# A change to a kernel

A Trainium2 kernel in raw Bass. Each change is traced through the code before it is run; then its result is given, and at the end why.

## The inputs

From the reference program:

~~~python
kernel_name = 'mk_xattn_ffn_d1_seqx_r4_c2f571'
~~~

The reference program's inputs, by name, type and shape:

~~~text
x: float32 [8, 512, 512]
ctx_2048: float32 [8, 64, 512]
itok_Sx4_0_63: int32 [512, 4]
L0_xattn_desc_router: float32 [64, 512]
L0_xattn_W_q: float32 [512, 512]
L0_xattn_b_q: float32 [512]
L0_ffn_Wg: float32 [8, 512]
L0_ffn_W1: float32 [1792, 512]
L0_ffn_W2: float32 [512, 1792]
L0_ffn_W3: float32 [1792, 512]
L0_ffn_A1: float32 [8, 32, 512]
L0_ffn_B1: float32 [8, 1792, 32]
L0_ffn_A2: float32 [8, 32, 1792]
L0_ffn_B2: float32 [8, 512, 32]
L0_ffn_A3: float32 [8, 32, 512]
L0_ffn_B3: float32 [8, 1792, 32]
~~~

## The kernel

This version passes the check below. Parts that the changes do not touch are left out, as marked.

~~~python
import concourse.bass as bass
from concourse import mybir
from contextlib import ExitStack
P = 128
B, S, H, F = 8, 512, 512, 1792
N, TOK = 64, 4
E, R = 8, 32
ER = E * R
KC = H // P
TT = S // P
FC = F // P
AC = ER // P
GROUPS = FC // 2
UPC = 2 * KC * P + 2 * AC * P
DNC = H + ER
WCOLS = UPC + DNC
LORA = 2 * KC * P
SELR = 32
EPS = 1e-5
FAR = 3.0e38
SCALE = float(H) ** -0.5
f32 = mybir.dt.float32
# ... lines 23 to 25 left out
ALU = mybir.AluOpType
ACT = mybir.ActivationFunctionType
def build_front(nc, io, scratch, keep):
    w_scr, x1_scr, xt_scr, sel_scr = scratch
    A13h, A13l, B2h, B2l, xt_raw, xt_hi, xt_lo = keep
    with ExitStack() as ctx:
        def sb(name, shape, dt=f32):
            return ctx.enter_context(nc.sbuf_tensor(name, shape, dt))
        def sem(name):
            return ctx.enter_context(nc.semaphore(name))
# ... lines 36 to 53 left out
        score_w = sb("score_w", [P, KC, N])
        score_b = sb("score_b", [1, N])
        w_nat = [sb(f"w_nat{j}", [P, WCOLS]) for j in range(2)]
        w_t = [sb(f"w_t{j}", [P, WCOLS]) for j in range(2)]
        x_in = sb("x_in", [P, 2, TT, H])
        ctx_in = sb("ctx_in", [N, H])
        x1 = sb("x1", [P, TT, H])
# ... lines 61 to 76 left out
        def bank(name):
            return ctx.enter_context(nc.psum_tensor(name, [P, 512], f32))
        pt = [bank(f"pt{i}") for i in range(5)]
# ... lines 80 to 87 left out
        sw_done = sem("sw_done")
        nat_in = [sem(f"nat_in{j}") for j in range(2)]
        wt_ready = sem("wt_ready")
        wt_done = sem("wt_done")
        ws_out = [sem(f"ws_out{j}") for j in range(2)]
        ws_wrap = sem("ws_wrap")
        x_loaded, ctx_loaded = sem("x_loaded"), sem("ctx_loaded")
# ... lines 95 to 113 left out
        NAT = [("W1", 0, H), ("W3", H, H), ("B1", 2 * H, ER), ("B3", 2 * H + ER, ER),
               ("W2", 2 * H + 2 * ER, H), ("A2", 3 * H + 2 * ER, ER)]
        NATS = 16 * len(NAT)
# ... lines 117 to 134 left out
        def _(sp):
            for dst, src in (
                (desc_nat[:, :], io["desc"]),
                (wq_nat[:, :, :], io["W_q"].rearrange("(k p) d -> p k d", p=P)),
                (bq_nat[:, :], io["b_q"].rearrange("(k p) -> k p", p=P)),
                (tok_i[:, :, :], io["tok"].rearrange("(i p) k -> p i k", p=P)),
            ):
                sp.dma_start(dst, src).then_inc(att_in, 16)
            for dst, src in (
                (a_nat[:, 0, :, :], io["A1"].rearrange("e r h -> (e r) h").rearrange("(a p) h -> p a h", p=P)),
                (a_nat[:, 1, :, :], io["A3"].rearrange("e r h -> (e r) h").rearrange("(a p) h -> p a h", p=P)),
                (b2_nat[:, 0, :, :], io["B2"][:, 0:P, :].rearrange("e p r -> p e r")),
                (b2_nat[:, 1, :, :], io["B2"][:, P:2 * P, :].rearrange("e p r -> p e r")),
                (b2_nat[:, 2, :, :], io["B2"][:, 2 * P:3 * P, :].rearrange("e p r -> p e r")),
                (b2_nat[:, 3, :, :], io["B2"][:, 3 * P:4 * P, :].rearrange("e p r -> p e r")),
                (wg_nat[:, :], io["Wg"]),
            ):
                sp.dma_start(dst, src).then_inc(small_in, 16)
            for j in range(2):
                nat_loads(sp, j, j * P)
            def val(x):
                return x if isinstance(x, int) else sp.snap(x)
            def store_rows(b):
                need, dst = val(TT * b + TT), xt_scr[val(b), :, :, :]
                sp.wait_ge(xt_done_b, need)
                sp.dma_start(dst, xtb[:, :, :]).then_inc(xt_out, 16)
            def store_table(b):
                need, dst = val(b + 2), sel_scr[val(b), :, :]
                sp.wait_ge(selt_done, need)
                sp.dma_start(dst, sel_t[:, :]).then_inc(sel_out, 16)
            with sp.Fori(0, GROUPS - 1) as i:
                store_rows(i)
                for j in range(2):
                    at, need = val(2 * P * i + (2 + j) * P), val(10 * i + (5 * j + 5))
                    sp.wait_ge(wt_ready, need)
                    nat_loads(sp, j, at)
                store_table(i)
            sp.wait_ge(xt_out, 16 + 16)
            sp.dma_start(xt_raw[:, :, :], xt_scr[0, :, :, :]).then_inc(first_in, 16)
            store_rows(GROUPS - 1)
            sp.wait_ge(ws_out[0], 16 * GROUPS + 16)
            sp.dma_start(w_scr[FC, :, :], w_scr[0, :, :]).then_inc(ws_wrap, 16)
            store_table(GROUPS - 1)
            store_rows(B - 1)
            store_table(B - 1)
        @block.gpsimd
        def _(pool):
            xr = io["x"].rearrange("b (i p) h -> b p i h", p=P)
            pool.dma_start(x_in[:, 0, :, :], xr[0, :, :, :]).then_inc(x_loaded, 16)
            pool.memset(ident[:, :], 0.0).then_inc(consts, 1)
            pool.wait_ge(consts, 1)
            pool.affine_select(out=ident[:, :], in_=ident[:, :], compare_op=ALU.not_equal, fill=1.0,
                               base=0, pattern=[[-1, P]], channel_multiplier=1).then_inc(consts, 1)
            pool.memset(ones_row[:, :], 1.0).then_inc(consts, 1)
            pool.memset(sel[:, :, :], 0.0).then_inc(consts, 1)
            pool.memset(wd[:, :, :], 0.0).then_inc(consts, 1)
            pool.iota(iota_set[:, :], pattern=[[1, N]], base=0, channel_multiplier=0,
                      allow_small_or_imprecise_dtypes=True).then_inc(consts, 1)
            pool.iota(iota_exp[:, :], pattern=[[1, E]], base=0, channel_multiplier=0,
                      allow_small_or_imprecise_dtypes=True).then_inc(consts, 1)
            pool.dma_start(ctx_in[:, :], io["ctx"][0, :, :]).then_inc(ctx_loaded, 16)
            pool.wait_ge(x_loaded, 16)
            pool.dma_start(x_in[:, 1, :, :], xr[1, :, :, :]).then_inc(x_loaded, 16)
            def val(x):
                return x if isinstance(x, int) else pool.snap(x)
            def after_a(b, ctx_next, x_next):
                need, need_x = val(TT * b + TT), val(16 * b + 32)
                slot, nxt, nxt2 = val(b & 1), val(b + 1), val(b + 2)
                pool.wait_ge(x1_done, need)
                pool.dma_start(x1_scr[b, :, :, :], x1[:, :, :]).then_inc(x1_out, 16)
                if ctx_next:
                    pool.dma_start(ctx_in[:, :], io["ctx"][nxt, :, :]).then_inc(ctx_loaded, 16)
                if x_next:
                    pool.wait_ge(x_loaded, need_x)
                    pool.dma_start(x_in[:, slot, :, :], xr[nxt2, :, :, :]).then_inc(x_loaded, 16)
            after_a(0, True, True)
            with pool.Fori(1, B - 2) as b:
                after_a(b, True, True)
            after_a(B - 2, True, False)
            after_a(B - 1, False, False)
            for s, n in ((x1_out, B), (xt_out, B + 1), (sel_out, B + 1), (ws_wrap, 1), (ws_out[0], GROUPS + 1),
                         (ws_out[1], GROUPS + 1)):
                pool.wait_ge(s, 16 * n)
        @block.tensor
        def _(pe):
            pe.wait_ge(consts, 7)
            pe.wait_ge(att_in, 16 * 4)
            for k in range(KC):
                pe.transpose(pt[4][:, k * N:(k + 1) * N], desc_nat[:, k * P:(k + 1) * P], ident[0:N, 0:N])
            pe.transpose(pt[4][:, KC * N:KC * N + KC], bq_nat[:, :], ident[0:KC, 0:KC]).then_inc(desc_ready, 1)
            pe.wait_ge(desc_done, 1)
            for d in range(KC):
# ... lines 227 to 234 left out
            def small_a():
                pe.wait_ge(small_in, 16 * 7)
                for bk in range(4):
                    m, half = bk // 2, bk % 2
                    for kk in range(2):
                        for a in range(AC):
                            k = 2 * half + kk
                            mm = pe.transpose(pt[bk][:, kk * ER + a * P:kk * ER + (a + 1) * P],
                                              a_nat[:, m, a, k * P:(k + 1) * P], ident[:, :])
                    mm.then_inc(small_t, 1)
# ... lines 245 to 268 left out
            def rows_a(b):
                for i in range(TT):
                    pe.wait_ge(xn_a, TT * b + (i + 1))
                    for k in range(KC):
                        mm = pe.transpose(pt[i][:, k * P:(k + 1) * P], xna[:, i, k * P:(k + 1) * P], ident[:, :])
                    mm.then_inc(xt_ready_a, 1)
            def rows_b(b):
                for i in range(TT):
                    pe.wait_ge(xn_b, TT * b + (i + 1))
                    for k in range(KC):
                        mm = pe.transpose(pt[i][:, k * P:(k + 1) * P], xnb[:, i, k * P:(k + 1) * P], ident[:, :])
                    mm.then_inc(xt_ready_b, 1)
            def scores(b):
                for i in range(TT):
                    pe.wait_ge(xt_done_a, TT * b + (i + 1))
                    for k in range(KC):
                        pe.matmul(p_sc[:, i * N:(i + 1) * N], xta[:, k, i * P:(i + 1) * P], score_w[:, k, :],
                                  start=(k == 0), stop=False)
                    mm = pe.matmul(p_sc[:, i * N:(i + 1) * N], ones_row[:, :], score_b[:, :], start=False, stop=True)
                mm.then_inc(sc_ready, 1)
            def logits(b):
                pe.wait_ge(selt_done, b + 1)
                for i in range(TT):
                    pe.wait_ge(xt_done_b, TT * b + (i + 1))
                    for k in range(KC):
                        mm = pe.matmul(p_lg[:, i * E:(i + 1) * E], xtb[:, k, i * P:(i + 1) * P], wg_t[:, k, :],
                                       start=(k == 0), stop=(k == KC - 1))
                mm.then_inc(lg_ready, 1)
            def table(b):
                for i in range(TT):
                    mm = pe.transpose(p_lg[0:SELR, i * P:(i + 1) * P], sel[:, i, :], ident[:, :])
                mm.then_inc(selt_ready, 1)
            def weights(b):
                for i in range(TT):
                    mm = pe.transpose(p_sc[:, i * P:(i + 1) * P], wd[:, i, :], ident[:, :])
                mm.then_inc(wdt_ready, 1)
# ... lines 305 to 345 left out
        def _(act):
            def small_hi_part(bk):
                act.wait_ge(small_t, bk + 1)
                if bk < 4:
                    dst = A13h[:, bk // 2, 2 * (bk % 2):2 * (bk % 2) + 2, :].rearrange("p k c -> p (k c)")
                else:
                    dst = B2h[:, bk - 4, :]
                act.activation(dst, pt[bk % 4][:, :], ACT.Copy).then_inc(small_hi, 1)
            def chunk(i, j):
                act.wait_ge(ws_out[j], 16 * i + 16)
                for t in range(5):
                    act.wait_ge(wt_ready, 10 * i + (5 * j + t + 1))
                    lo, hi = 512 * t, min(512 * (t + 1), WCOLS)
                    act.activation(w_t[j][:, lo:hi], pt[t][:, 0:hi - lo], ACT.Copy).then_inc(wt_done, 1)
                act.wait_ge(wt_done, 10 * i + (5 * j + 5))
                act.dma_start(w_scr[2 * i + j, :, :], w_t[j][:, :]).then_inc(ws_out[j], 16)
            def root(b, norm, ve, sd):
                act.wait_ge(ve, b + 1)
                act.activation(norm[3][:, :, 0], norm[2][:, :, 0], ACT.Sqrt).then_inc(sd, 1)
            def take(b, dst, ready, done):
                for i in range(TT):
                    act.wait_ge(ready, TT * b + (i + 1))
                    act.activation(dst[:, :, i * P:(i + 1) * P], pt[i][:, :].rearrange("p (k t) -> p k t", k=KC),
                                   ACT.Copy).then_inc(done, 1)
            def expo(b, best, gap, eg, scale):
                act.wait_ge(gap, b + 1)
                act.activation(best[3][:, :, 0], best[2][:, :, 0], ACT.Exp, scale=scale).then_inc(eg, 1)
            def take_table(b):
                act.wait_ge(sel_out, 16 * b + 16)
                act.wait_ge(selt_ready, b + 1)
                act.activation(sel_t[:, :], p_lg[0:SELR, :], ACT.Copy).then_inc(selt_done, 1)
            def take_weights(b):
                act.wait_ge(wdt_ready, b + 1)
                act.activation(wd_t[:, :], p_sc[0:N, :], ACT.Copy).then_inc(wdt_done, 1)
            def rows_in_b(b):
                act.wait_ge(xt_out, 16 * b + 16)
                take(b, xtb, xt_ready_b, xt_done_b)
# ... lines 383 to 415 left out
        def _(v):
# ... lines 417 to 419 left out
            def counter(s, base):
                count = [0]
                def link(ins, carrier=None):
                    count[0] += 1
                    ins.then_inc(s, 1)
                    v.wait_ge(s, base + count[0])
                    if carrier is not None:
                        v.tensor_copy(carrier_cells[:, carrier:carrier + 1], credit[:, 0:1])
                return link, count
            def small_lo_part(bk):
                v.wait_ge(small_hi, bk + 1)
                if bk < 4:
                    at = (slice(None), bk // 2, slice(2 * (bk % 2), 2 * (bk % 2) + 2), slice(None))
                    h, lo = A13h[at].rearrange("p k c -> p (k c)"), A13l[at].rearrange("p k c -> p (k c)")
                else:
                    h, lo = B2h[:, bk - 4, :], B2l[:, bk - 4, :]
                v.tensor_tensor(lo, pt[bk % 4][:, :], h.bitcast(f32), ALU.subtract).then_inc(small_lo, 1)
# ... lines 437 to 448 left out
            ORDER_N, ORDER_A, ORDER_B = 2 + 5, 1 + 6 + 1, 1 + 6
# ... lines 450 to 486 left out
            def softmax_two(b, best, order_s, per, at, eg):
                e, den, w = best[3], best[4], best[5]
                link, count = counter(order_s, per * b + at)
                v.wait_ge(eg, b + 1)
                link(v.tensor_scalar(den[:, :, 0], e[:, :, 0], 1.0, None, ALU.add))
                link(v.reciprocal(w[:, :, 0], den[:, :, 0]))
                link(v.tensor_tensor(w[:, :, 1], e[:, :, 0], w[:, :, 0], ALU.mult))
                return at + count[0]
            def x_of(b):
                return x_in[:, b & 1, :, :] if isinstance(b, int) else x_in[:, v.snap(b & 1), :, :]
            def stats_a(b):
                v.wait_ge(x_loaded, 16 * b + 16)
                stats(b, x_of(b), norm_a, norm_order_a, ve_a)
            def stats_b(b):
                v.wait_ge(x1_done, TT * b + TT)
                stats(b, x1, norm_b, norm_order_b, ve_b)
            def normalise_a(b):
                normalise(b, x_of(b), xna, norm_a, norm_order_a, sd_a, xn_a)
            def normalise_b(b):
                normalise(b, x1, xnb, norm_b, norm_order_b, sd_b, xn_b)
            def best_sets(b):
                v.wait_ge(sc_ready, b + 1)
                link, count = counter(order_a, ORDER_A * b)
                link(v.tensor_tensor(sc[:, :, :], p_sc[:, 0:TT * N].rearrange("p (i n) -> p i n", i=TT),
                                     penalty[:, :, :], ALU.add), carrier=2)
                two_best(b, sc, iota_set, N, best_a, bidx_a, order_a, ORDER_A, 1, gap_a,
                         oh[:, 0, :, :], oh[:, 1, :, :])
            def best_experts(b):
                v.wait_ge(lg_ready, b + 1)
                link, count = counter(order_b, ORDER_B * b)
                link(v.tensor_copy(lg[:, :, :], p_lg[:, 0:TT * E].rearrange("p (i n) -> p i n", i=TT)), carrier=3)
                two_best(b, lg, iota_exp, E, best_b, bidx_b, order_b, ORDER_B, 1, gap_b,
                         sel[:, :, 0:E], sel[:, :, E:2 * E])
            def mixture_weights(b):
                at = softmax_two(b, best_a, order_a, ORDER_A, 1 + 3, eg_a)
                link, count = counter(order_a, ORDER_A * b + at)
                for s in range(2):
                    ins = v.tensor_tensor(oh[:, s, :, :], oh[:, s, :, :],
                                          best_a[5][:, :, s:s + 1].to_broadcast([P, TT, N]), ALU.mult)
                link(ins)
                v.tensor_tensor(wd[:, :, 0:N], oh[:, 0, :, :], oh[:, 1, :, :], ALU.add).then_inc(wd_done, 1)
                assert at + 1 == ORDER_A
            def routing_table(b):
                at = softmax_two(b, best_b, order_b, ORDER_B, 1 + 3, eg_b)
                v.tensor_tensor(sel[:, :, 2 * E:3 * E], sel[:, :, E:2 * E], sel[:, :, 0:E], ALU.subtract)
                v.tensor_copy(sel[:, :, 3 * E:3 * E + 2], best_b[5][:, :, :]).then_inc(sel_done, 1)
                assert at == ORDER_B
            def residual(b):
                if not isinstance(b, int) or b:
                    v.wait_ge(x1_out, 16 * b)
                x = x_of(b)
                for i in range(TT):
                    v.wait_ge(mix_ready, TT * b + (i + 1))
                    v.tensor_tensor(x1[:, i, :], (p_mix, pt[4])[i % 2][:, :], x[:, i, :], ALU.add)\
                     .then_inc(x1_done, 1)
            stats_a(0)
            v.wait_ge(desc_ready, 1)
            v.tensor_copy(desc_t[:, :, :], pt[4][:, 0:KC * N].rearrange("p (k n) -> p k n", k=KC))
            v.tensor_copy(bq_col[:, :], pt[4][:, KC * N:KC * N + KC]).then_inc(desc_done, 1)
            normalise_a(0)
            allowed_sets()
# ... lines 548 to 557 left out
            v.wait_ge(small_t, 7)
            v.tensor_copy(wg_t[:, :, :], pt[2][:, 0:KC * E].rearrange("p (k n) -> p k n", k=KC)).then_inc(small_lo, 1)
            stats_a(1)
            normalise_a(1)
            stats_b(0)
            normalise_b(0)
            def turn(b, last):
                best_sets(b)
                if not last:
                    stats_a(b + 1)
                mixture_weights(b)
                best_experts(b - 1)
                residual(b)
                if not last:
                    normalise_a(b + 1)
# ... lines 573 to 584 left out
def build_ffn(nc, out, scratch, keep):
    w_scr, x1_scr, xt_scr, sel_scr = scratch
    A13h, A13l, B2h, B2l, xt_raw, xt_hi, xt_lo = keep
    with ExitStack() as ctx:
        def sb(name, shape, dt=f32):
            return ctx.enter_context(nc.sbuf_tensor(name, shape, dt))
        def sem(name):
            return ctx.enter_context(nc.semaphore(name))
        def pair(name, shape, dt=f32):
            return [sb(f"{name}{j}", shape, dt) for j in range(2)]
        up_raw, dn_raw = pair("up_raw", [P, UPC]), pair("dn_raw", [P, DNC])
        up_hi, up_lo = pair("up_hi", [P, UPC], f32r), pair("up_lo", [P, UPC], f32r)
        dn_hi, dn_lo = pair("dn_hi", [P, DNC], f32r), pair("dn_lo", [P, DNC], f32r)
        am_hi = sb("am_hi", [P, 2, 2, AC, S], f32r)
        am_lo = sb("am_lo", [P, 2, 2, AC, S], f32r)
        mask_a = sb("mask_a", [P, 2, AC, S])
# ... lines 601 to 605 left out
        s_hi, s_lo = pair("s_hi", [P, S], f32r), pair("s_lo", [P, S], f32r)
# ... lines 607 to 610 left out
        x1p = [ctx.enter_context(nc.psum_tensor(f"x1p{j}", [P, S], f32)) for j in range(2)]
        x3p = [ctx.enter_context(nc.psum_tensor(f"x3p{j}", [P, S], f32)) for j in range(2)]
        dp = [ctx.enter_context(nc.psum_tensor(f"dp{i}", [P, 512], f32)) for i in range(4)]
        up_in = [sem(f"up_in{j}") for j in range(2)]
        dn_in = [sem(f"dn_in{j}") for j in range(2)]
        up_hi_done = [sem(f"up_hi_done{j}") for j in range(2)]
        dn_hi_done = [sem(f"dn_hi_done{j}") for j in range(2)]
        up_ready = [sem(f"up_ready{j}") for j in range(2)]
        dn_ready = [sem(f"dn_ready{j}") for j in range(2)]
        xt_in, xt_hi_done, xt_ready = sem("xt_in"), sem("xt_hi_done"), sem("xt_ready")
        rw_in, mask_a_in, mask_g_in, acc_in = sem("rw_in"), sem("mask_a_in"), sem("mask_g_in"), sem("acc_in")
        dp_ready, dp_free = sem("dp_ready"), sem("dp_free")
        ah_done, al_done = sem("ah_done"), sem("al_done")
        am0, am1 = sem("am0"), sem("am1")
        x1a, x3a, x1b, x3b = sem("x1a"), sem("x3a"), sem("x1b"), sem("x3b")
        silu0, silu1 = sem("silu0"), sem("silu1")
        p_done, q_done, s_done = sem("p_done"), sem("q_done"), sem("s_done")
        ph, sh, sl = sem("ph"), sem("sh"), sem("sl")
        g_done, gh, gl = sem("g_done"), sem("gh"), sem("gl")
# ... lines 630 to 632 left out
        DPB = 8 * GROUPS + 4
        def dp_base(b, g, last=False):
            late = isinstance(g, int) and g == GROUPS - 1 and not last
            return b * DPB + g * 8 + (8 if late else 4)
        def blocks(eng, body):
            with eng.Fori(0, B - 1) as b:
                body(b, False)
            body(B - 1, True)
        def pairs_of_chunks(eng, group, b, last):
            group(b, 0, last)
            with eng.Fori(1, GROUPS - 1) as g:
                group(b, g, last)
            group(b, GROUPS - 1, last)
        @block.sync
        def _(sp):
            def val(x):
                return x if isinstance(x, int) else sp.snap(x)
            def load(sem_free, need, dst, src, sem_in):
                need = val(need)
                sp.wait_ge(sem_free, need)
                sp.dma_start(dst, src).then_inc(sem_in, 16)
            def load_masks(dst, which, b, sem_in):
                for s, m in enumerate(which):
                    for e in range(E):
                        a, r0 = e // (P // R), (e % (P // R)) * R
                        sp.dma_start(dst[r0:r0 + R, s, a, :], sel_scr[b, m * E + e, :].partition_broadcast(R))\
                          .then_inc(sem_in, 16)
            def load_rw(b):
                for s in range(2):
                    sp.dma_start(rw[:, s, :], sel_scr[b, 3 * E + s, :].partition_broadcast(P)).then_inc(rw_in, 16)
            def group(b, g):
                q1 = val(b * GROUPS + g + 1)
                load(up_ready[1], q1, up_raw[1][:, :], w_scr[val(2 * g + 1), :, 0:UPC], up_in[1])
                for j in range(2):
                    load(dn_ready[j], q1, dn_raw[j][:, :], w_scr[val(2 * g + j), :, UPC:WCOLS], dn_in[j])
                load(up_ready[0], q1, up_raw[0][:, :], w_scr[val(2 * g + 2), :, 0:UPC], up_in[0])
            def body(b, last):
                group(b, 0)
                need = val(AC * b + 1)
                sp.wait_ge(gl, need)
                load_masks(mask_g, (1, 2), b, mask_g_in)
                load(y_out, 16 * b + 16, acc[:, :, :], x1_scr[b, :, :, :], acc_in)
                if not last:
                    load(xt_ready, KC * b + (KC + 1), xt_raw[:, :, :], xt_scr[val(b + 1), :, :, :], xt_in)
                    need0, need1 = val(2 * AC * b + 2 * AC), val(2 * AC * b + (2 * AC + 1))
                    nxt = val(b + 1)
                    sp.wait_ge(am0, need0)
                    sp.wait_ge(am1, need1)
                    load_masks(mask_a, (0, 2), nxt, mask_a_in)
                with sp.Fori(1, GROUPS) as g:
                    group(b, g)
                if not last:
                    nxt = val(b + 1)
                    need = val(FC * b + (FC + 2))
                    sp.wait_ge(q_done, need)
                    load_rw(nxt)
            sp.dma_start(up_raw[0][:, :], w_scr[0, :, 0:UPC]).then_inc(up_in[0], 16)
            load_masks(mask_a, (0, 2), 0, mask_a_in)
            load_rw(0)
            blocks(sp, body)
        @block.gpsimd
        def _(pool):
            def up_split(j, n):
                pool.wait_ge(up_hi_done[j], n)
                pool.tensor_tensor(up_lo[j][:, :], up_raw[j][:, :], up_hi[j][:, :].bitcast(f32), ALU.subtract)\
                    .then_inc(up_ready[j], 1)
            def dn_split(j, n):
                pool.wait_ge(dn_hi_done[j], n)
                pool.tensor_tensor(dn_lo[j][:, :], dn_raw[j][:, :], dn_hi[j][:, :].bitcast(f32), ALU.subtract)\
                    .then_inc(dn_ready[j], 1)
            def masked(b):
                pool.wait_ge(mask_a_in, 32 * E * (b + 1))
                for t in range(2 * AC):
                    m, a = t // AC, t % AC
                    pool.wait_ge(al_done, b * 2 * AC + (t + 1))
                    for dst, src in ((am_hi, gate0), (am_lo, gate1)):
                        ins = pool.tensor_tensor(dst[:, m, 1, a, :], src[t % 2][:, :], mask_a[:, 1, a, :], ALU.mult)
                    ins.then_inc(am1, 1)
            def body(b, last):
                with pool.Fori(0, GROUPS) as g:
                    q = b * GROUPS + g
                    up_split(1, q + 1)
                    up_split(0, q + 2)
                    dn_split(0, q + 1)
                    dn_split(1, q + 1)
                if not last:
                    masked(b + 1)
            up_split(0, 1)
            masked(0)
            blocks(pool, body)
        @block.scalar
        def _(act):
            def up_split(j, n):
                act.wait_ge(up_in[j], 16 * n)
                act.activation(up_hi[j][:, :], up_raw[j][:, :], ACT.Copy).then_inc(up_hi_done[j], 1)
            def dn_split(j, n):
                act.wait_ge(dn_in[j], 16 * n)
                act.activation(dn_hi[j][:, :], dn_raw[j][:, :], ACT.Copy).then_inc(dn_hi_done[j], 1)
            def xt_split(b):
                act.wait_ge(xt_in, 16 * b)
                for k in range(KC):
                    act.activation(xt_hi[:, k, :], xt_raw[:, k, :], ACT.Copy).then_inc(xt_hi_done, 1)
            def a_split(b, at):
                for t in range(2 * AC):
                    act.wait_ge(dp_ready, at + (t + 1))
                    if t >= 2:
                        act.wait_ge(am0, b * 2 * AC + (t - 1))
                        act.wait_ge(am1, b * 2 * AC + t)
                    act.activation(gate0[t % 2][:, :].bitcast(f32r), dp[t][:, :], ACT.Copy).then_inc(ah_done, 1)
            def group(b, g, last):
                q = b * GROUPS + g
                n = q * 2
                final = isinstance(g, int) and g == GROUPS - 1
                for j in range(2):
                    act.wait_ge(x1a, n + (j + 1))
                    act.activation(gate0[j][:, :], x1p[j][:, :], ACT.Silu).then_inc(silu0, 1)
                    if j == 0:
                        up_split(1, q + 1)
                    elif final and not last:
                        act.wait_ge(x3a, n + 2)
                        xt_split(b + 1)
                    act.wait_ge(x1b, n + (j + 1))
                    act.activation(gate1[j][:, :], x1p[j][:, :], ACT.Silu).then_inc(silu1, 1)
                    if j == 0:
                        act.wait_ge(dp_ready, b * DPB + g * 8 + 4)
                    act.wait_ge(p_done, n + (j + 1))
                    act.activation(p_hi[j][:, :], pq[j][:, :], ACT.Copy).then_inc(ph, 1)
                    act.wait_ge(s_done, n + (j + 1))
                    act.activation(s_hi[j][:, :], sq[j][:, :], ACT.Copy).then_inc(sh, 1)
                    if j == 0:
                        up_split(0, q + 2)
                        dn_split(0, q + 1)
                        dn_split(1, q + 1)
            def body(b, last):
                act.wait_ge(am1, 2 * AC * b + (2 * AC + 1))
                pairs_of_chunks(act, group, b, last)
                if not last:
                    a_split(b + 1, b * DPB + (DPB - 8))
                for a in range(AC):
                    act.wait_ge(g_done, b * AC + (a + 1))
                    act.activation(g_hi[a][:, :], g_acc[:, 0, a, :], ACT.Copy).then_inc(gh, 1)
                act.wait_ge(dp_free, dp_base(b, GROUPS - 1, last) + 12)
                act.dma_start(out[b, :, :].rearrange("(i p) h -> p i h", p=P), acc[:, :, :]).then_inc(y_out, 16)
            up_split(0, 1)
            a_split(0, 0)
            blocks(act, body)
            act.wait_ge(y_out, 16 * B + 16)
        @block.vector
        def _(v):
            for x, (s, n) in enumerate(((dp_free, 4), (silu1, 2), (q_done, 2), (up_ready[1], 1), (dn_ready[0], 1),
                                        (dn_ready[1], 1), (gl, 1), (xt_ready, KC + 1), (am1, 1),
                                        (xt_hi_done, KC), (y_out, 16))):
                v.memset(credit[:, x:x + 1], 0.0).then_inc(s, n)
            def zero_g():
                v.memset(g_acc[:, :, :, :], 0.0).then_inc(g_zero, 1)
            def xt_split(b):
                for k in range(KC):
                    v.wait_ge(xt_hi_done, b * KC + (k + 1))
                    v.tensor_tensor(xt_lo[:, k, :], xt_raw[:, k, :], xt_hi[:, k, :].bitcast(f32), ALU.subtract)\
                     .then_inc(xt_ready, 1)
            def masked(b):
                v.wait_ge(mask_a_in, 32 * E * (b + 1))
                for t in range(2 * AC):
                    m, a = t // AC, t % AC
                    v.wait_ge(ah_done, b * 2 * AC + (t + 1))
                    v.tensor_tensor(gate1[t % 2][:, :].bitcast(f32r), dp[t][:, :], gate0[t % 2][:, :], ALU.subtract)\
                     .then_inc(dp_free, 1)
                    v.tensor_tensor(am_hi[:, m, 0, a, :], gate0[t % 2][:, :], mask_a[:, 0, a, :], ALU.mult)\
                     .then_inc(al_done, 1)
                    v.wait_ge(al_done, b * 2 * AC + (t + 1))
                    v.tensor_tensor(am_lo[:, m, 0, a, :], gate1[t % 2][:, :], mask_a[:, 0, a, :], ALU.mult)\
                     .then_inc(am0, 1)
            def g_adds(at):
                for t in range(2 * AC):
                    v.wait_ge(dp_ready, at + (t + 1))
                    to = g_acc[:, t // AC, t % AC, :]
                    v.tensor_tensor(to, dp[t][:, :], to, ALU.add).then_inc(dp_free, 1)
            def out_adds(at):
                for i in range(TT):
                    v.wait_ge(dp_ready, at + (2 * AC + i + 1))
                    v.tensor_tensor(acc[:, i, :], dp[i][:, :], acc[:, i, :], ALU.add).then_inc(dp_free, 1)
            def group(b, g, last):
                n = b * FC + g * 2
                final = isinstance(g, int) and g == GROUPS - 1
                for j in range(2):
                    v.wait_ge(silu0, n + (j + 1))
                    v.tensor_tensor(gate0[j][:, :], gate0[j][:, :], rw[:, 0, :], ALU.mult).then_inc(gate, 1)
                    v.wait_ge(gate, n * 2 + (2 * j + 1))
                    v.wait_ge(x3a, n + (j + 1))
                    v.tensor_tensor(pq[j][:, :], x3p[j][:, :], gate0[j][:, :], ALU.mult).then_inc(p_done, 1)
                    if j == 0 and not (isinstance(g, int) and g == 0):
                        v.wait_ge(g_zero, b + 1)
                        v.wait_ge(acc_in, 16 * (b + 1))
                        g_adds(b * DPB + g * 8 - 4)
                        out_adds(b * DPB + g * 8 - 4)
                    if j == 1 and final and not last:
                        xt_split(b + 1)
                    v.wait_ge(silu1, n + (j + 3))
                    v.tensor_tensor(gate1[j][:, :], gate1[j][:, :], rw[:, 1, :], ALU.mult).then_inc(gate, 1)
                    v.wait_ge(gate, n * 2 + (2 * j + 2))
                    v.wait_ge(x3b, n + (j + 1))
                    v.tensor_tensor(sq[j][:, :], x3p[j][:, :], gate1[j][:, :], ALU.mult).then_inc(q_done, 1)
                    v.wait_ge(q_done, n + (j + 3))
                    v.tensor_tensor(sq[j][:, :], sq[j][:, :], pq[j][:, :], ALU.add).then_inc(s_done, 1)
                    v.wait_ge(ph, n + (j + 1))
                    v.tensor_tensor(p_lo[j][:, :], pq[j][:, :], p_hi[j][:, :].bitcast(f32), ALU.subtract)
                    v.wait_ge(sh, n + (j + 1))
                    v.tensor_tensor(s_lo[j][:, :], sq[j][:, :], s_hi[j][:, :].bitcast(f32), ALU.subtract)\
                     .then_inc(sl, 1)
            def body(b, last):
                v.wait_ge(rw_in, 32 * (b + 1))
                pairs_of_chunks(v, group, b, last)
                if not last:
                    masked(b + 1)
                at = dp_base(b, GROUPS - 1, last)
                g_adds(at)
                v.wait_ge(mask_g_in, 32 * E * (b + 1))
                v.wait_ge(dp_free, at + 8)
                for a in range(AC):
                    v.tensor_tensor(g_acc[:, 0, a, :], g_acc[:, 0, a, :], mask_g[:, 0, a, :], ALU.mult)
                    v.tensor_tensor(g_acc[:, 1, a, :], g_acc[:, 1, a, :], mask_g[:, 1, a, :], ALU.mult)\
                     .then_inc(g_prod, 1)
                for a in range(AC):
                    v.wait_ge(g_prod, b * AC + (a + 1))
                    v.tensor_tensor(g_acc[:, 0, a, :], g_acc[:, 0, a, :], g_acc[:, 1, a, :], ALU.subtract)\
                     .then_inc(g_done, 1)
                for a in range(AC):
                    v.wait_ge(gh, b * AC + (a + 1))
                    v.tensor_tensor(g_lo[a][:, :], g_acc[:, 0, a, :], g_hi[a][:, :].bitcast(f32), ALU.subtract)\
                     .then_inc(gl, 1)
                out_adds(at)
                if not last:
                    v.wait_ge(gl, AC * b + (AC + 1))
                    zero_g()
            zero_g()
# ... lines 868 to 870 left out
        def _(pe):
            def product(dst, operands, start, stop):
                for x, (lh, ll, rh, rl) in enumerate(operands):
                    for y, (lhs, rhs) in enumerate(((lh, rh), (lh, rl), (ll, rh))):
                        mm = pe.matmul(dst, lhs, rhs, start=start and x == 0 and y == 0,
                                       stop=stop and x == len(operands) - 1 and y == 2, skip_group_check=True)
                return mm
            def base(j, m):
                at = m * KC * P
                return [(up_hi[j][:, at + k * P:at + (k + 1) * P], up_lo[j][:, at + k * P:at + (k + 1) * P],
                         xt_hi[:, k, :], xt_lo[:, k, :]) for k in range(KC)]
            def lora(j, m, s):
                at = LORA + m * AC * P
                return [(up_hi[j][:, at + a * P:at + (a + 1) * P], up_lo[j][:, at + a * P:at + (a + 1) * P],
                         am_hi[:, m, s, a, :], am_lo[:, m, s, a, :]) for a in range(AC)]
            def a_tiles(b, at):
                for t in range(2 * AC):
                    m, a = t // AC, t % AC
                    pe.wait_ge(dp_free, at + (t + 1))
                    c = slice(a * P, (a + 1) * P)
                    for k in range(KC):
                        if t == 0:
                            pe.wait_ge(xt_ready, b * KC + (k + 2))
                        mm = product(dp[t][:, :], [(A13h[:, m, k, c], A13l[:, m, k, c], xt_hi[:, k, :],
                                                    xt_lo[:, k, :])], k == 0, k == KC - 1)
                    mm.then_inc(dp_ready, 1)
            def down(b, g, at, finish=False):
                q = b * GROUPS + g
                for j in range(2):
                    pe.wait_ge(dn_ready[j], q + 2)
                pe.wait_ge(sl, q * 2 + 2)
                for t in range(2 * AC):
                    pe.wait_ge(dp_free, at + (t + 1))
                    c = slice(H + (t % AC) * P, H + (t % AC + 1) * P)
                    hi, lo = (s_hi, s_lo) if t < AC else (p_hi, p_lo)
                    product(dp[t][:, :], [(dn_hi[j][:, c], dn_lo[j][:, c], hi[j][:, :], lo[j][:, :])
                                          for j in range(2)], True, True).then_inc(dp_ready, 1)
                for i in range(TT):
                    pe.wait_ge(dp_free, at + (2 * AC + i + 1))
                    c = slice(i * P, (i + 1) * P)
                    mm = product(dp[i][:, :], [(s_hi[j][:, c], s_lo[j][:, c], dn_hi[j][:, 0:H], dn_lo[j][:, 0:H])
                                               for j in range(2)], True, not finish)
                    if not finish:
                        mm.then_inc(dp_ready, 1)
                if finish:
                    pe.wait_ge(gl, AC * b + (AC + 1))
                    for i in range(TT):
                        c = slice(i * P, (i + 1) * P)
                        product(dp[i][:, :], [(g_hi[a][:, c], g_lo[a][:, c], B2h[:, a, :], B2l[:, a, :])
                                              for a in range(AC)], False, True).then_inc(dp_ready, 1)
            def group(b, g, last):
                q = b * GROUPS + g
                n = q * 2
                opening = isinstance(g, int) and g == 0
                for j in range(2):
                    pe.wait_ge(up_ready[j], q + (1 + j))
                    pe.wait_ge(silu1, n + (j + 1))
                    product(x1p[j][:, :], base(j, 0), True, False)
                    if opening and j == 0:
                        pe.wait_ge(am0, b * 2 * AC + 2 * AC)
                    product(x1p[j][:, :], lora(j, 0, 0), False, True).then_inc(x1a, 1)
                    pe.wait_ge(q_done, n + (j + 1))
                    product(x3p[j][:, :], base(j, 1) + lora(j, 1, 0), True, True).then_inc(x3a, 1)
                    if j == 0 and not opening:
                        down(b, g - 1, b * DPB + g * 8 - 4)
                    pe.wait_ge(silu0, n + (j + 1))
                    if opening and j == 0:
                        pe.wait_ge(am1, b * 2 * AC + (2 * AC + 1))
                    product(x1p[j][:, :], lora(j, 0, 1), False, True).then_inc(x1b, 1)
                    pe.wait_ge(p_done, n + (j + 1))
                    product(x3p[j][:, :], lora(j, 1, 1), False, True).then_inc(x3b, 1)
            def body(b, last):
                pairs_of_chunks(pe, group, b, last)
                if not last:
                    a_tiles(b + 1, b * DPB + (DPB - 8))
                down(b, GROUPS - 1, dp_base(b, GROUPS - 1, last), finish=True)
            a_tiles(0, 0)
            blocks(pe, body)
def build(nc, io, out):
    def dram(name, shape):
        return nc.dram_tensor(name, shape, f32, kind="Internal").ap()
    scratch = (dram("w_scr", (FC + 1, P, WCOLS)), dram("x1_scr", (B, P, TT, H)),
               dram("xt_scr", (B, P, KC, S)), dram("sel_scr", (B, SELR, S)))
    with (nc.sbuf_tensor("A13h", [P, 2, KC, ER], f32r) as A13h, nc.sbuf_tensor("A13l", [P, 2, KC, ER], f32r) as A13l,
          nc.sbuf_tensor("B2h", [P, AC, H], f32r) as B2h, nc.sbuf_tensor("B2l", [P, AC, H], f32r) as B2l,
          nc.sbuf_tensor("xt_raw", [P, KC, S], f32) as xt_raw, nc.sbuf_tensor("xt_hi", [P, KC, S], f32r) as xt_hi,
          nc.sbuf_tensor("xt_lo", [P, KC, S], f32r) as xt_lo):
        keep = (A13h, A13l, B2h, B2l, xt_raw, xt_hi, xt_lo)
        build_front(nc, io, scratch, keep)
        build_ffn(nc, out, scratch, keep)
_INS = {"x": "x", "ctx_2048": "ctx", "itok_Sx4_0_63": "tok", "L0_xattn_desc_router": "desc", "L0_xattn_W_q": "W_q",
# ... lines 962 to 964 left out
def kernel(**inputs):
# ... lines 966 to 971 left out
    for name, short in _INS.items():
        a = _np.ascontiguousarray(inputs[name])
        arrays[f"in_{name}"] = a
        io[short] = nc.dram_tensor(f"in_{name}", a.shape, _mybir.dt.from_np(a.dtype), kind="ExternalInput").ap()
    out = nc.dram_tensor("out_0", (B, S, H), _mybir.dt.float32, kind="ExternalOutput").ap()
# ... lines 977 to 980 left out
~~~

## The check

Each version is built for the chip and then run in the instruction-level simulator with its race detector on. The run must end, and the outputs must be finite and agree with the reference within bounds. A version can fail by a data race, a semaphore race, a deadlock, NaN or inf, wrong values, a read of memory that it has not written, or a refusal by the build. The simulator fills memory that was never written with NaN and refuses most reads of bytes that still belong to an earlier tile. The race detector takes semaphore waits and drains, with what follows from them, as order. Queue order serves between TensorE's matmuls and transposes, except in the row-tile case below; on another engine it does not order a compute instruction's write after an earlier compute instruction's read, whatever the distance. It also counts as data races, when nothing orders them, two engines on one PSUM bank and 32-partition quadrant, reads included; two matmuls from different row tiles of one tiling mode into one bank and quadrant; and two Pool instructions in which different Q7 cores both read or both write the same 16 partitions, the cores being counted from each operand's start partition. A wait on an engine's compute instruction covers its earlier compute instructions. Most reads of SBUF or PSUM bytes last written under another tensor's name are refused, padding included.

## Change 1, to the kernel above

~~~diff
--- before.py
+++ after.py
@@ -54,7 +54,7 @@
         score_w = sb("score_w", [P, KC, N])
         score_b = sb("score_b", [1, N])
         w_nat = [sb(f"w_nat{j}", [P, WCOLS]) for j in range(2)]
-        w_t = [sb(f"w_t{j}", [P, WCOLS]) for j in range(2)]
+        w_split = [sb(f"w_split{j}", [P, 2, WCOLS], f32r) for j in range(2)]
         x_in = sb("x_in", [P, 2, TT, H])
         ctx_in = sb("ctx_in", [N, H])
         x1 = sb("x1", [P, TT, H])
@@ -88,6 +88,7 @@
         sw_done = sem("sw_done")
         nat_in = [sem(f"nat_in{j}") for j in range(2)]
         wt_ready = sem("wt_ready")
+        wt_hi = sem("wt_hi")
         wt_done = sem("wt_done")
         ws_out = [sem(f"ws_out{j}") for j in range(2)]
         ws_wrap = sem("ws_wrap")
@@ -173,7 +174,7 @@
             sp.dma_start(xt_raw[:, :, :], xt_scr[0, :, :, :]).then_inc(first_in, 16)
             store_rows(GROUPS - 1)
             sp.wait_ge(ws_out[0], 16 * GROUPS + 16)
-            sp.dma_start(w_scr[FC, :, :], w_scr[0, :, :]).then_inc(ws_wrap, 16)
+            sp.dma_start(w_scr[FC, :, :, :], w_scr[0, :, :, :]).then_inc(ws_wrap, 16)
             store_table(GROUPS - 1)
             store_rows(B - 1)
             store_table(B - 1)
@@ -356,9 +357,9 @@
                 for t in range(5):
                     act.wait_ge(wt_ready, 10 * i + (5 * j + t + 1))
                     lo, hi = 512 * t, min(512 * (t + 1), WCOLS)
-                    act.activation(w_t[j][:, lo:hi], pt[t][:, 0:hi - lo], ACT.Copy).then_inc(wt_done, 1)
+                    act.activation(w_split[j][:, 0, lo:hi], pt[t][:, 0:hi - lo], ACT.Copy).then_inc(wt_hi, 1)
                 act.wait_ge(wt_done, 10 * i + (5 * j + 5))
-                act.dma_start(w_scr[2 * i + j, :, :], w_t[j][:, :]).then_inc(ws_out[j], 16)
+                act.dma_start(w_scr[2 * i + j, :, :, :], w_split[j][:, :, :].bitcast(f32)).then_inc(ws_out[j], 16)
             def root(b, norm, ve, sd):
                 act.wait_ge(ve, b + 1)
                 act.activation(norm[3][:, :, 0], norm[2][:, :, 0], ACT.Sqrt).then_inc(sd, 1)
@@ -539,6 +540,13 @@
                     v.wait_ge(mix_ready, TT * b + (i + 1))
                     v.tensor_tensor(x1[:, i, :], (p_mix, pt[4])[i % 2][:, :], x[:, i, :], ALU.add)\
                      .then_inc(x1_done, 1)
+            def weights_lo(i):
+                for j in range(2):
+                    for t in range(5):
+                        v.wait_ge(wt_hi, 10 * i + (5 * j + t + 1))
+                        lo, hi = 512 * t, min(512 * (t + 1), WCOLS)
+                        v.tensor_tensor(w_split[j][:, 1, lo:hi], pt[t][:, 0:hi - lo],
+                                        w_split[j][:, 0, lo:hi].bitcast(f32), ALU.subtract).then_inc(wt_done, 1)
             stats_a(0)
             v.wait_ge(desc_ready, 1)
             v.tensor_copy(desc_t[:, :, :], pt[4][:, 0:KC * N].rearrange("p (k n) -> p k n", k=KC))
@@ -566,6 +574,7 @@
                 if not last:
                     stats_a(b + 1)
                 mixture_weights(b)
+                weights_lo(b - 1)
                 best_experts(b - 1)
                 residual(b)
                 if not last:
@@ -592,9 +601,7 @@
             return ctx.enter_context(nc.semaphore(name))
         def pair(name, shape, dt=f32):
             return [sb(f"{name}{j}", shape, dt) for j in range(2)]
-        up_raw, dn_raw = pair("up_raw", [P, UPC]), pair("dn_raw", [P, DNC])
-        up_hi, up_lo = pair("up_hi", [P, UPC], f32r), pair("up_lo", [P, UPC], f32r)
-        dn_hi, dn_lo = pair("dn_hi", [P, DNC], f32r), pair("dn_lo", [P, DNC], f32r)
+        up, dn = pair("up", [P, 2, UPC], f32r), pair("dn", [P, 2, DNC], f32r)
         am_hi = sb("am_hi", [P, 2, 2, AC, S], f32r)
         am_lo = sb("am_lo", [P, 2, 2, AC, S], f32r)
         mask_a = sb("mask_a", [P, 2, AC, S])
@@ -613,10 +620,6 @@
         dp = [ctx.enter_context(nc.psum_tensor(f"dp{i}", [P, 512], f32)) for i in range(4)]
         up_in = [sem(f"up_in{j}") for j in range(2)]
         dn_in = [sem(f"dn_in{j}") for j in range(2)]
-        up_hi_done = [sem(f"up_hi_done{j}") for j in range(2)]
-        dn_hi_done = [sem(f"dn_hi_done{j}") for j in range(2)]
-        up_ready = [sem(f"up_ready{j}") for j in range(2)]
-        dn_ready = [sem(f"dn_ready{j}") for j in range(2)]
         xt_in, xt_hi_done, xt_ready = sem("xt_in"), sem("xt_hi_done"), sem("xt_ready")
         rw_in, mask_a_in, mask_g_in, acc_in = sem("rw_in"), sem("mask_a_in"), sem("mask_g_in"), sem("acc_in")
         dp_ready, dp_free = sem("dp_ready"), sem("dp_free")
@@ -661,11 +664,12 @@
                 for s in range(2):
                     sp.dma_start(rw[:, s, :], sel_scr[b, 3 * E + s, :].partition_broadcast(P)).then_inc(rw_in, 16)
             def group(b, g):
-                q1 = val(b * GROUPS + g + 1)
-                load(up_ready[1], q1, up_raw[1][:, :], w_scr[val(2 * g + 1), :, 0:UPC], up_in[1])
+                q = b * GROUPS + g
+                load(q_done, 2 * q + 2, up[1][:, :, :].bitcast(f32), w_scr[val(2 * g + 1), :, :, 0:UPC], up_in[1])
                 for j in range(2):
-                    load(dn_ready[j], q1, dn_raw[j][:, :], w_scr[val(2 * g + j), :, UPC:WCOLS], dn_in[j])
-                load(up_ready[0], q1, up_raw[0][:, :], w_scr[val(2 * g + 2), :, 0:UPC], up_in[0])
+                    load(dp_free, b * DPB + g * 8 + 8, dn[j][:, :, :].bitcast(f32),
+                         w_scr[val(2 * g + j), :, :, UPC:WCOLS], dn_in[j])
+                load(q_done, 2 * q + 3, up[0][:, :, :].bitcast(f32), w_scr[val(2 * g + 2), :, :, 0:UPC], up_in[0])
             def body(b, last):
                 group(b, 0)
                 need = val(AC * b + 1)
@@ -686,20 +690,12 @@
                     need = val(FC * b + (FC + 2))
                     sp.wait_ge(q_done, need)
                     load_rw(nxt)
-            sp.dma_start(up_raw[0][:, :], w_scr[0, :, 0:UPC]).then_inc(up_in[0], 16)
+            sp.dma_start(up[0][:, :, :].bitcast(f32), w_scr[0, :, :, 0:UPC]).then_inc(up_in[0], 16)
             load_masks(mask_a, (0, 2), 0, mask_a_in)
             load_rw(0)
             blocks(sp, body)
         @block.gpsimd
         def _(pool):
-            def up_split(j, n):
-                pool.wait_ge(up_hi_done[j], n)
-                pool.tensor_tensor(up_lo[j][:, :], up_raw[j][:, :], up_hi[j][:, :].bitcast(f32), ALU.subtract)\
-                    .then_inc(up_ready[j], 1)
-            def dn_split(j, n):
-                pool.wait_ge(dn_hi_done[j], n)
-                pool.tensor_tensor(dn_lo[j][:, :], dn_raw[j][:, :], dn_hi[j][:, :].bitcast(f32), ALU.subtract)\
-                    .then_inc(dn_ready[j], 1)
             def masked(b):
                 pool.wait_ge(mask_a_in, 32 * E * (b + 1))
                 for t in range(2 * AC):
@@ -709,25 +705,12 @@
                         ins = pool.tensor_tensor(dst[:, m, 1, a, :], src[t % 2][:, :], mask_a[:, 1, a, :], ALU.mult)
                     ins.then_inc(am1, 1)
             def body(b, last):
-                with pool.Fori(0, GROUPS) as g:
-                    q = b * GROUPS + g
-                    up_split(1, q + 1)
-                    up_split(0, q + 2)
-                    dn_split(0, q + 1)
-                    dn_split(1, q + 1)
                 if not last:
                     masked(b + 1)
-            up_split(0, 1)
             masked(0)
             blocks(pool, body)
         @block.scalar
         def _(act):
-            def up_split(j, n):
-                act.wait_ge(up_in[j], 16 * n)
-                act.activation(up_hi[j][:, :], up_raw[j][:, :], ACT.Copy).then_inc(up_hi_done[j], 1)
-            def dn_split(j, n):
-                act.wait_ge(dn_in[j], 16 * n)
-                act.activation(dn_hi[j][:, :], dn_raw[j][:, :], ACT.Copy).then_inc(dn_hi_done[j], 1)
             def xt_split(b):
                 act.wait_ge(xt_in, 16 * b)
                 for k in range(KC):
@@ -746,9 +729,7 @@
                 for j in range(2):
                     act.wait_ge(x1a, n + (j + 1))
                     act.activation(gate0[j][:, :], x1p[j][:, :], ACT.Silu).then_inc(silu0, 1)
-                    if j == 0:
-                        up_split(1, q + 1)
-                    elif final and not last:
+                    if j == 1 and final and not last:
                         act.wait_ge(x3a, n + 2)
                         xt_split(b + 1)
                     act.wait_ge(x1b, n + (j + 1))
@@ -759,10 +740,6 @@
                     act.activation(p_hi[j][:, :], pq[j][:, :], ACT.Copy).then_inc(ph, 1)
                     act.wait_ge(s_done, n + (j + 1))
                     act.activation(s_hi[j][:, :], sq[j][:, :], ACT.Copy).then_inc(sh, 1)
-                    if j == 0:
-                        up_split(0, q + 2)
-                        dn_split(0, q + 1)
-                        dn_split(1, q + 1)
             def body(b, last):
                 act.wait_ge(am1, 2 * AC * b + (2 * AC + 1))
                 pairs_of_chunks(act, group, b, last)
@@ -773,14 +750,12 @@
                     act.activation(g_hi[a][:, :], g_acc[:, 0, a, :], ACT.Copy).then_inc(gh, 1)
                 act.wait_ge(dp_free, dp_base(b, GROUPS - 1, last) + 12)
                 act.dma_start(out[b, :, :].rearrange("(i p) h -> p i h", p=P), acc[:, :, :]).then_inc(y_out, 16)
-            up_split(0, 1)
             a_split(0, 0)
             blocks(act, body)
             act.wait_ge(y_out, 16 * B + 16)
         @block.vector
         def _(v):
-            for x, (s, n) in enumerate(((dp_free, 4), (silu1, 2), (q_done, 2), (up_ready[1], 1), (dn_ready[0], 1),
-                                        (dn_ready[1], 1), (gl, 1), (xt_ready, KC + 1), (am1, 1),
+            for x, (s, n) in enumerate(((dp_free, 4), (silu1, 2), (q_done, 2), (gl, 1), (xt_ready, KC + 1), (am1, 1),
                                         (xt_hi_done, KC), (y_out, 16))):
                 v.memset(credit[:, x:x + 1], 0.0).then_inc(s, n)
             def zero_g():
@@ -877,11 +852,11 @@
                 return mm
             def base(j, m):
                 at = m * KC * P
-                return [(up_hi[j][:, at + k * P:at + (k + 1) * P], up_lo[j][:, at + k * P:at + (k + 1) * P],
+                return [(up[j][:, 0, at + k * P:at + (k + 1) * P], up[j][:, 1, at + k * P:at + (k + 1) * P],
                          xt_hi[:, k, :], xt_lo[:, k, :]) for k in range(KC)]
             def lora(j, m, s):
                 at = LORA + m * AC * P
-                return [(up_hi[j][:, at + a * P:at + (a + 1) * P], up_lo[j][:, at + a * P:at + (a + 1) * P],
+                return [(up[j][:, 0, at + a * P:at + (a + 1) * P], up[j][:, 1, at + a * P:at + (a + 1) * P],
                          am_hi[:, m, s, a, :], am_lo[:, m, s, a, :]) for a in range(AC)]
             def a_tiles(b, at):
                 for t in range(2 * AC):
@@ -897,18 +872,18 @@
             def down(b, g, at, finish=False):
                 q = b * GROUPS + g
                 for j in range(2):
-                    pe.wait_ge(dn_ready[j], q + 2)
+                    pe.wait_ge(dn_in[j], 16 * q + 16)
                 pe.wait_ge(sl, q * 2 + 2)
                 for t in range(2 * AC):
                     pe.wait_ge(dp_free, at + (t + 1))
                     c = slice(H + (t % AC) * P, H + (t % AC + 1) * P)
                     hi, lo = (s_hi, s_lo) if t < AC else (p_hi, p_lo)
-                    product(dp[t][:, :], [(dn_hi[j][:, c], dn_lo[j][:, c], hi[j][:, :], lo[j][:, :])
+                    product(dp[t][:, :], [(dn[j][:, 0, c], dn[j][:, 1, c], hi[j][:, :], lo[j][:, :])
                                           for j in range(2)], True, True).then_inc(dp_ready, 1)
                 for i in range(TT):
                     pe.wait_ge(dp_free, at + (2 * AC + i + 1))
                     c = slice(i * P, (i + 1) * P)
-                    mm = product(dp[i][:, :], [(s_hi[j][:, c], s_lo[j][:, c], dn_hi[j][:, 0:H], dn_lo[j][:, 0:H])
+                    mm = product(dp[i][:, :], [(s_hi[j][:, c], s_lo[j][:, c], dn[j][:, 0, 0:H], dn[j][:, 1, 0:H])
                                                for j in range(2)], True, not finish)
                     if not finish:
                         mm.then_inc(dp_ready, 1)
@@ -923,7 +898,7 @@
                 n = q * 2
                 opening = isinstance(g, int) and g == 0
                 for j in range(2):
-                    pe.wait_ge(up_ready[j], q + (1 + j))
+                    pe.wait_ge(up_in[j], 16 * q + 16)
                     pe.wait_ge(silu1, n + (j + 1))
                     product(x1p[j][:, :], base(j, 0), True, False)
                     if opening and j == 0:
@@ -949,7 +924,7 @@
 def build(nc, io, out):
     def dram(name, shape):
         return nc.dram_tensor(name, shape, f32, kind="Internal").ap()
-    scratch = (dram("w_scr", (FC + 1, P, WCOLS)), dram("x1_scr", (B, P, TT, H)),
+    scratch = (dram("w_scr", (FC + 1, P, 2, WCOLS)), dram("x1_scr", (B, P, TT, H)),
                dram("xt_scr", (B, P, KC, S)), dram("sel_scr", (B, SELR, S)))
     with (nc.sbuf_tensor("A13h", [P, 2, KC, ER], f32r) as A13h, nc.sbuf_tensor("A13l", [P, 2, KC, ER], f32r) as A13l,
           nc.sbuf_tensor("B2h", [P, AC, H], f32r) as B2h, nc.sbuf_tensor("B2l", [P, AC, H], f32r) as B2l,
~~~

### Trace

Step 1, the diff in order.
- `w_t[j]` [P, 2304] becomes `w_split[j]` [P, 2, 2304] f32r.
- Semaphore `wt_hi` is new.
- The wrap copy gains an axis.
- ACT `chunk` writes half 0 and increments `wt_hi`. Its store takes both halves through an f32 bitcast.
- DVE `weights_lo` writes half 1 and increments `wt_done`. It is called in `turn` after `mixture_weights(b)`.
- FFN: `up`, `dn` replace raw/hi/lo tensors. Eight semaphores go.
- SP `group` waits on `q_done` and `dp_free`.
- Pool and ACT splits go, with three credits.
- PE reads `up`, `dn` and waits on `up_in`, `dn_in`.
- `w_scr` becomes [15, P, 2, 2304].

Step 2, front space. `w_split` takes 2·2·2304·4 = 36864 bytes against 18432. The growth is 18 KiB per partition. The tensors whose shapes are printed or implied (keep 49152, `w_nat` 18432, `w_split` 36864, `x_in` 16384, four transposed or normalised row tensors about 32768, and the rest) come to roughly 205 KB of about 208 KiB. Declarations in lines 36 to 76 are left out, so no exact total can be formed. The FFN shrinks.

Step 3, can PE overwrite `pt[t]` while DVE still reads it? ACT reads `pt[t]` after `wt_ready`, then increments `wt_hi`. DVE waits `wt_hi >= 10*i + 5*j + t + 1`, so the ACT and DVE reads of one bank never overlap. For i=0: j=0 waits 1..5, j=1 waits 6..10. For i=3: 31..40. For i=6: 61..70. `wt_done` now fires after the second reader, and a PE wait on it covers both. `rows_a` waits only on `xn_a`, produced by `normalise_a(b + 1)`, which follows `weights_lo(b - 1)` on DVE. That covers banks 0 to 3. Bank 4 goes to `mixture`, whose waits are left out. ACT's own `act.wait_ge(wt_done, 10 * i + (5 * j + 5))` at least carries DVE's reads into anything ACT signals later. No printed line leaves a gap.

Step 4, is `w_split` stored whole and reused safely? The store waits for `wt_done` at 5, 10, ..., 70. The fifth DVE write implies all five ACT writes through `wt_hi`. The last slice is 2048:2304, 256 columns, and both halves are filled. Reuse: ACT waits `ws_out[j] >= 16*i + 16` before half 0, and DVE's half 1 follows ACT through `wt_hi`. Operands are one PSUM tensor and one SBUF tensor with an f32r output, the form of `small_lo_part`, legal for DVE. DMA sees f32 on both sides, hence no cast, which matters because the Trainium skill's DMA page ties casts to the GpSimd queue.

Step 5, could `weights_lo` create a cycle? ACT `chunk` now blocks on DVE, and DVE blocks on ACT and PE. DVE reaches it after `best_sets(b)` and `mixture_weights(b)`, which need `sc_ready` and `eg_a`. If ACT ran chunk(b-1) before `expo` of set b, both would stop. The order in ACT lines 383 to 415 and PE lines 305 to 345 is left out. SP's printed order is `store_rows(i)`, reloads gated by `wt_ready`, `store_table(i)`. This fits chunks lying between rows_b(b-1) and table(b-1), and DVE has `weights_lo` just before `best_experts(b - 1)`. Turns 1..7 would give i = 0..6, equal to GROUPS. Part of `turn` is unseen; nothing printed shows a cycle.

Step 6, when is `up[1]` free? Chunk index c raises `q_done` to c+3 with the credit of 2. The last read of `up[1]` in group q-1 is `x3b` of c = 2q-1, giving 2q+2, exactly the wait. At q=0 the credit 2 suffices. At q=1 it needs 4, c=1. At q=55 it needs 112, c=109. DVE waits `x3b` before that increment, and PE's matmuls complete in order.

Step 7, `up[0]` reloads for q+1 after c=2q: 2q+3. That is 3 at q=0, 113 at q=55. PE waits `up_in[j] >= 16*q + 16`. For j=0 the initial load plus q loads give q+1 completions; for j=1 the load of group q is number q+1. The next DMA on either semaphore issues only after PE consumed the previous load, so no two in-flight loads share a count.

Step 8, `dn`. Ready counts start at 0 and free counts at 4. `a_tiles(0,0)` brings free to 8, so `dn` for b=0, g=0 waits 8 and goes. down(0,0) runs in g=1 with at=4, ready reaches 12 and free 16; the load for g=1 waits 16. At g=6 it waits 56: down(0,5) has at=44, free 56. For b=1, g=0: down(0,6) has at=56, ready 64, free 68; the wait is 60+8=68. At b=7, g=6: 420+56=476, and down(7,5) has at=464, free 476. The counts agree. `dn_in` waits 16q+16 for the group passed in, load number q+1.

Step 9, does SP's longer hold on `dn` starve anything? In group(1,0), SP blocks until block 0's final `out_adds`. These need `gl`, which DVE raises, and `mask_g`, acc, `xt_raw`, `mask_a`, these four all loaded in body(0), while `load_rw(1)` was already issued. `up[0]` for q=7 was loaded in group(0,6) and `up[1]` precedes `dn` in the queue. In g=6, down(b,5) needs `dn` of g=5, already issued. No cycle.

Step 10, what did the removed blocks order? ACT's rewrite of `p_hi`/`s_hi` keeps `dp_ready >= b*DPB + g*8 + 4`: 12 at g=1, ready after down(0,0). Pool's `masked(b+1)` now follows directly, but `al_done` comes after DVE, `ah_done`, `dp_ready` of `a_tiles(b+1)`, hence after PE's last read of `am_hi`, `am_lo`. The removed semaphores have no printed user left. Credit columns shift down within the old width.

Step 11, bytes and names. `up`, `dn` are filled in both halves by DMA under their own names before PE reads. `w_scr[14]` copies both halves of `w_scr[0]`. The values stored were rounded when written as f32r, so a bit copy keeps them. PE consumes f32r bytes that a DMA wrote through an f32 view; whether the builder tracks the rounding producer is not shown, and the Trainium skill does not say.

Step 12, the last `up[0]` load at q=55 has no waiter now, since ACT's `up_split(0, q + 2)` is gone. Nothing printed reads or reuses those bytes afterwards, and `w_scr` has no later writer. It is a loose end, not a shown fault.

Step 13, weighing. No certain fault was found. Remaining risks are a builder objection to DMA-written f32r operands, the unseen ACT and PE order around `weights_lo`, and front space. The riskiest new access is the `dn` overwrite, closed by `load(dp_free, b * DPB + g * 8 + 8, ...)`. The forecast is that it passes.

Verdict before the run: it passes the check (chance of passing: 66 in 100).

### Result

The version failed with a semaphore race.

~~~text
SemaphoreRace: The program ends on core 0 but no engine of the core is ordered after these semaphore increments. Wait for each on core 0 before the program ends (a plain Pool drain also waits for Pool's own DMAs):
  semaphore $155 up_in0: SP (I-2037) (incremented it to 912)
~~~

## Trying a fix

Step 12 named this load and called its missing waiter a loose end. The message is that loose end: `up_in0` reaches 16 * 57 = 912, and PE's last wait on it is 16 * 55 + 16 = 896. The repair must supply a final wait for 912.

~~~diff
--- before.py
+++ after.py
@@ -695,4 +695,5 @@
             load_rw(0)
             blocks(sp, body)
+            sp.wait_ge(up_in[0], 16 * B * GROUPS + 16)
         @block.gpsimd
         def _(pool):
~~~

The wait asks for 16 * 8 * 7 + 16 = 912, the initial load plus 56 reloads, so SP is ordered after the last increment. It cannot block: the last load needs only `q_done` 113, which DVE passes in the final group. The last `up_in[1]` and `dn_in` counts, 896, are already waited for by PE. No space or other count changes. What remains is a value fault or a check that runs only after this one, and the message names no other semaphore. Chance of passing: 91 in 100.

The patched version passed the check.

The run confirms that the wait for 912 on SP ends the semaphore race and that no second fault was hidden behind it; the patched version was not run on a chip. The patch cures the fault, because the end of the program now follows the landing of the last load. It gives up no part of the change. The same wait at the end of another engine's program, such as ACT beside its `y_out` wait, would also order the increment.

## Why change 1 failed

The deciding rule comes from the message: each semaphore increment by a DMA has to be ordered before the program ends, whether or not anything reads the loaded bytes. In the passing kernel ACT's `up_split(0, q + 2)` ran `act.wait_ge(up_in[j], 16 * n)` with n = 57 in the last group, which covered this load.

No matmul reads that load, so the output values were not at stake. Whether a chip would be harmed by a DMA still in flight at the end is unclear.

The trace in hindsight. Step 12 found the place and closed it wrongly, as "a loose end, not a shown fault". It tested whether the bytes are read or reused, and passed over the increment. Step 13 then left this load off its list of risks and found no certain fault, though step 12 had shown one. The check counts semaphore races apart from data races, and the kernel itself shows the care needed. Pool's closing loop in the front part waits out `x1_out`, `xt_out`, `sel_out`, `ws_wrap` and `ws_out`, and ACT ends on `act.wait_ge(y_out, 16 * B + 16)`.

Step 7 counted the loads per semaphore against the wait `16*q + 16`, but stopped at the start of a group and did not compare the final total with the last wait. Step 10 asked what the removed blocks ordered, yet did not look at the wait on `up_in[0]`, a semaphore that stays, inside the removed `up_split`. The counts in steps 6 and 8 hold on a recount.

To carry over. When a change removes a consumer that also waited on a DMA's semaphore, compare each such semaphore's final total with the largest wait left, above all for a prefetch that runs one trip past the last use.
